# A change to a kernel

A Trainium2 kernel in raw Bass. Each change is traced through the code before it is run; then its result is given, and at the end why.

## The inputs

From the reference program:

~~~python
kernel_name = 'mk_gnn_resnorm_d4_gnn_r32_2a44a5'
~~~

The reference program's inputs, by name, type and shape:

~~~text
x: float32 [3125, 128]
src: int32 [53125]
dst: int32 [53125]
edge_type_8: int32 [53125]
L0_gnn_message_W: float32 [8, 128, 128]
L0_gnn_message_b: float32 [8, 128]
L0_gnn_gru_w_ih: float32 [384, 128]
L0_gnn_gru_w_hh: float32 [384, 128]
L0_gnn_gru_b_ih: float32 [384]
L0_gnn_gru_b_hh: float32 [384]
L1_gnn_W1: float32 [128, 128]
L1_gnn_b1: float32 [128]
L1_gnn_W2: float32 [128, 128]
L1_gnn_b2: float32 [128]
L1_gnn_c1_Wl: float32 [128, 128]
L1_gnn_c1_bl: float32 [128]
L1_gnn_c1_Wr: float32 [128, 128]
L1_gnn_c2_Wl: float32 [128, 128]
L1_gnn_c2_bl: float32 [128]
L1_gnn_c2_Wr: float32 [128, 128]
L2_gnn_weight: float32 [8, 128, 128]
L2_gnn_self_loop_weight: float32 [128, 128]
L2_gnn_bias: float32 [128]
L3_gnn_W: float32 [128, 128]
L3_gnn_att: float32 [4, 64]
L3_gnn_bias: float32 [128]
~~~

## The kernel

This version passes the check below. Parts that the changes do not touch are left out, as marked.

~~~python
import concourse.bass as bass
from concourse import mybir
from concourse.alu_op_type import AluOpType as ALU
from contextlib import ExitStack
F32 = mybir.dt.float32
BF16 = mybir.dt.bfloat16
I32 = mybir.dt.int32
ACT = mybir.ActivationFunctionType
AX = mybir.AxisListType
ds = bass.ds
P = 128
NODES, EDGES, FEAT, TYPES = 3125, 53125, 128, 8
HEADS, HEAD_F = 4, 32
TILES = -(-NODES // P)
PADN = TILES * P
FULL = NODES // P
# ... lines 17 to 32 stand in the diff
AW = 132
TROW = FEAT + HEADS + 6
FAR = 2.0 ** 100
EPS = 1e-5
# ... lines 37 to 62 stand in the diff
        def sb(name, shape, dt=F32):
            return ctx.enter_context(nc.sbuf_tensor(name, shape, dt))
        def sem(name):
            return ctx.enter_context(nc.semaphore(name))
        typed_table = nc.dram_tensor("typed_table", (PADN * TYPES, FEAT), F32, kind="Internal").ap()
        node_table = nc.dram_tensor("node_table", (PADN, FEAT), F32, kind="Internal").ap()
# ... lines 69 to 75 stand in the diff
        hT = sb("hT", [P, PADN])
        rows = sb("rows", [P, TILES * TROW])
        acc = sb("acc", [P, (TILES + 1) * AW])
        work = sb("work", [P, GROUP * TYPES * FEAT])
        typed_out = work[:, :].rearrange("p (j n) -> p j n", j=GROUP)
# ... lines 81 to 92 left out
        identf = sb("identf", [P, P])
# ... lines 94 to 100 left out
        lane = sb("lane", [P, P])
        laneb = sb("laneb", [P, P], BF16)
# ... lines 103 to 113 left out
        e_zero = sb("e_zero", [P, PER])
        rowtot = sb("rowtot", [P, TILES + 1])
        bk = sb("bk", [P, 12, TILES + 1])
        bki = sb("bki", [P, 4, TILES + 1], I32)
        bad = sb("bad", [P, 2])
# ... lines 119 to 136 stand in the diff
        ohm = sb("ohm", [P, SLOTS, HALVES, P], BF16)
        ohT = sb("ohT", [P, SLOTS, HALVES, P])
        aT = sb("aT", [12, SLOTS, HALVES, P], BF16)
        cm = sb("cm", [P, SLOTS, 12])
        lg = sb("lg", [P, SLOTS, 3, HALVES, HEADS])
# ... lines 142 to 151 left out
        den = sb("den", [P, TILES, HEADS])
        spl = sb("spl", [P, 2, TILES, HEADS])
        loaded_x, loaded_w, loaded_e = sem("loaded_x"), sem("loaded_w"), sem("loaded_e")
        pool_seq, const_ready = sem("pool_seq"), sem("const_ready")
        dve_seq, dve_pace = sem("dve_seq"), sem("dve_pace")
# ... lines 157 to 165 stand in the diff
        pace = sem("pace")
        typed_done = [sem(f"typed_done{k}") for k in range(2)]
        typed_evac = [sem(f"typed_evac{k}") for k in range(2)]
        typed_written = [[sem(f"typed_written{k}_{j}") for j in range(GROUP)] for k in range(2)]
        table_written = {k: sem(f"table_written{k}") for k in (1, 2, 4,)}
        arrived = [sem(f"arrived{b}") for b in range(SLOTS)]
        ix_ready = sem("ix_ready")
        oh_ready = sem("oh_ready")
        product = sem("product")
        acc_done = sem("acc_done")
# ... lines 176 to 189 left out
        std_ready = [sem(f"std_ready{k}") for k in range(5)]
# ... lines 191 to 197 stand in the diff
        block = ctx.enter_context(nc.Block())
# ... lines 199 to 201 left out
        def region(r, width=GW):
            return PS[:, 1024 * r:1024 * r + width]
        def bank(b, n=512, p=P):
            return PS[0:p, 512 * b:512 * b + n]
# ... lines 206 to 247 left out
        def _(pool):
            steps = [0]
            def link(ins):
                steps[0] += 1
                ins.then_inc(pool_seq, 1)
                pool.wait_ge(pool_seq, steps[0])
# ... lines 254 to 263 left out
            link(pool.affine_select(out=ident4[:, :, :], in_=ident4[:, :, :], compare_op=ALU.not_equal, fill=FAR,
                                    base=0, pattern=[[0, HEADS], [-1, P]], channel_multiplier=1))
            link(pool.memset(onesf[:, :], 1.0))
            link(pool.affine_select(out=below[:, :], in_=onesf[:, :], compare_op=ALU.is_gt, fill=0.0,
                                    base=0, pattern=[[1, P]], channel_multiplier=-1))
            link(pool.memset(headsel[:, :, :], 1.0))
            link(pool.affine_select(out=headsel[:, :, :], in_=headsel[:, :, :], compare_op=ALU.is_ge, fill=0.0,
                                    base=0, pattern=[[-3, HEADS], [0, P]], channel_multiplier=1))
            link(pool.affine_select(out=headsel[:, :, :], in_=headsel[:, :, :], compare_op=ALU.is_ge, fill=0.0,
                                    base=2, pattern=[[3, HEADS], [0, P]], channel_multiplier=-1))
# ... lines 274 to 280 stand in the diff
            pool.wait_ge(code_ready, 1)
            pool.wait_ge(order_known, 1)
            disorder = pool.value_load(flag[0:1, 0:1], min_val=0, max_val=1)
            with pool.If(disorder > 0):
                pool.wait_ge(place_ready, 1)
                with pool.Fori(0, PER) as t:
# ... lines 287 to 291 left out
                    pool.indirect_dma_start(list_code, bass.IndirectOffsetOnAxis(ap=scat[:, 0:1], axis=0),
                                            scat[:, 1:2], None).then_inc(scattered, 16)
                    pool.indirect_dma_start(list_dst, bass.IndirectOffsetOnAxis(ap=scat[:, 0:1], axis=0),
                                            scat[:, 2:3], None).then_inc(scattered, 16)
                    pool.wait_ge(scattered, t * 32 + 32)
                    pool.sem_inc(pace, 1)
            with pool.Else():
                pool.dma_start(list_code.rearrange("(p t) a -> p (t a)", t=PER), e_code[:, :]).then_inc(scattered, 16)
# ... lines 300 to 332 stand in the diff
                act.dma_start(wraw[:, n, :], w).then_inc(loaded_w, 16)
# ... lines 334 to 355 left out
            def typed(k):
                def unit(i, j, half, first):
                    u = 2 * j + half
                    act.wait_ge(typed_done[k], i * (2 * GROUP) + u + 1)
                    if not first and half == 0:
                        act.wait_ge(typed_written[k][j], i * 16)
                    act.activation(typed_out[:, j, 512 * half:512 * half + 512], bank(u % 5), ACT.Copy).then_inc(typed_evac[k], 1)
                for j in range(GROUP):
                    for half in range(2):
                        unit(0, j, half, True)
                with act.Fori(1, GROUPS) as i:
                    for j in range(GROUP):
# ... lines 368 to 388 stand in the diff
                act.wait_ge(gates_done, i * 4 + 1)
# ... lines 390 to 395 left out
                act.wait_ge(x_again[0], i + 1)
# ... lines 397 to 403 stand in the diff
                act.wait_ge(linear_done[1], i + 1)
# ... lines 405 to 411 stand in the diff
                act.wait_ge(linear_done[2], i + 1)
                act.activation(cT[:, :], region(1), ACT.Relu, bias=bcol[:, B_C2:B_C2 + 1]).then_inc(hidden_T[2], 1)
                norm(2, i)
# ... lines 415 to 421 stand in the diff
                norm(3, i)
                act.wait_ge(x_again[3], i + 1)
                act.activation(xT[:, ds(i * GW, GW)], region(2), ACT.Copy).then_inc(x_T[3], 1)
            def beat(at):
                w = at(LEAD + LAG_EXP)
                if w.within():
                    act.wait_ge(logits, w.count())
                    act.activation(rescale[:, w.slot, :], dm[:, w.slot, :], ACT.Exp)
                    act.activation(wm[:, w.slot, :, :, HEAD_F], wd[:, w.slot, :, :], ACT.Exp).then_inc(weights, 1)
                u = at(0)
# ... lines 432 to 438 stand in the diff
                    act.activation(oh[:, o.slot, :, :], ohm[:, o.slot, :, :], ACT.Copy, bias=1.0).then_inc(oh_float, 1)
                t = at(LEAD + LAG_TURN)
                if t.within():
# ... lines 442 to 448 stand in the diff
        def _(pe):
            def turn_group(r, source, i):
                for j in range(GROUP):
                    last = pe.transpose(PS[:, 1024 * r + j * P:1024 * r + (j + 1) * P],
                                        source(i, j), identf[:, :])
# ... lines 454 to 483 left out
            def typed(k, w):
                def unit(i, j, half, first):
# ... lines 486 to 490 left out
                    if k == 0:
                        last = pe.matmul(bank(u % 5), onesb[:, :], L0b_parts[:, 512 * half:512 * half + 512], start=False, stop=True)
                    last.then_inc(typed_done[k], 1)
# ... lines 494 to 499 left out
            pe.wait_ge(xT_ready, GROUPS)
# ... lines 501 to 528 stand in the diff
                linear(1, [(wT[:, IH, :], whole(mT)), (wT[:, HH, :], of(xT, i))]).then_inc(gates_done, 1)
# ... lines 530 to 538 left out
                pe.wait_ge(hidden_T[0], i + 1)
# ... lines 540 to 546 stand in the diff
                pe.wait_ge(agg_T[1], i + 1)
# ... lines 548 to 550 left out
                pe.wait_ge(hidden2_T[1], i + 1)
# ... lines 552 to 558 stand in the diff
                pe.wait_ge(agg_T[2], i + 1)
# ... lines 560 to 564 left out
                pe.wait_ge(x_T[2], i + 1)
# ... lines 566 to 572 stand in the diff
                    last = pe.matmul(PS[:, j * P:(j + 1) * P], acc[:, ds(i * (GROUP * AW) + j * AW, P)], identf[:, :],
                                     start=False, stop=True)
                last.then_inc(linear_done[3], 1)
# ... lines 576 to 580 left out
                WA = FEAT + 2 * HEADS
# ... lines 582 to 586 left out
            def beat(at):
# ... lines 588 to 606 left out
                if m.within():
# ... lines 608 to 610 left out
                    for half in range(HALVES):
                        b = 1 + 2 * (m.slot % 2) + half
                        pe.matmul(bank(b), ohm[:, m.slot, half, :], ident4[:, :, :].rearrange("p h e -> p (h e)"), start=True, stop=True)
                        for h in range(HEADS):
                            last = pe.matmul(PS[:, 512 * b + h * P:512 * b + (h + 1) * P], headsel[:, h, :], aT[:, m.slot, half, :],
                                             start=False, stop=True, skip_group_check=True)
                    last.then_inc(masked, 1)
                t = at(LAG_TURN)
                if t.within():
# ... lines 620 to 633 stand in the diff
            def link(ins):
                steps[0] += 1
                ins.then_inc(dve_seq, 1)
                dve.wait_ge(dve_seq, steps[0])
# ... lines 638 to 660 left out
            for b in range(TILES + 1):
                link(dve.tensor_scalar(e_f[:, :], e_g[:, :], float(b), None, ALU.is_equal))
                ins = dve.tensor_reduce(rowtot[:, b:b + 1], e_f[:, :], AX.X, ALU.add)
                if b < TILES:
                    link(ins)
            ins.then_inc(rowtot_ready, 1)
# ... lines 667 to 672 stand in the diff
            link(dve.tensor_tensor_scan(bk[:, END, :], bk[:, CNT, :], bk[:, ZERO, :], 0.0, ALU.add, ALU.add))
            link(dve.tensor_tensor(bk[:, START, :], bk[:, END, :], bk[:, CNT, :], ALU.subtract))
            link(dve.tensor_tensor(base[:, :], bank(7, TILES + 1), bk[:, START, :], ALU.add))
# ... lines 676 to 707 stand in the diff
                dve.memset(e_zero[:, :], 0.0).then_inc(sort_seq, 1)
                dve.wait_ge(sort_seq, 2)
                with dve.Fori(0, TILES + 1) as b:
                    dve.tensor_scalar(e_f[:, :], e_g[:, :], lane[:, ds(b, 1)], None, ALU.is_equal).then_inc(sort_seq, 1)
                    dve.wait_ge(sort_seq, b * 4 + 3)
                    dve.tensor_tensor_scan(e_cum[:, :], e_f[:, :], e_zero[:, :], 0.0, ALU.add, ALU.add).then_inc(sort_seq, 1)
                    dve.wait_ge(sort_seq, b * 4 + 4)
                    dve.scalar_tensor_tensor(out=e_cum[:, :], in0=e_cum[:, :], scalar=base[:, ds(b, 1)], in1=e_f[:, :],
                                             op0=ALU.add, op1=ALU.mult).then_inc(sort_seq, 1)
                    dve.wait_ge(sort_seq, b * 4 + 5)
                    dve.tensor_tensor(e_pos[:, :], e_pos[:, :], e_cum[:, :], ALU.add).then_inc(sort_seq, 1)
                    dve.wait_ge(sort_seq, b * 4 + 6)
                dve.memset(bad[:, 1:2], 0.0).then_inc(place_ready, 1)
            with dve.Else():
                dve.memset(bad[:, 1:2], 0.0).then_inc(place_ready, 1)
# ... lines 723 to 752 stand in the diff
                def beat(at):
                    now, add = at(0), at(3)
                    if now.within():
                        one_hot(k, now)
                    if add.within():
                        tile = tile_of(add)
                        dve.wait_ge(product, add.count(0, k))
                        if add.after(1):
# ... lines 761 to 767 stand in the diff
                def begin(self, i):
                    self.i, self.n = i, 0
                def __call__(self, ins):
                    self.n += 1
                    ins.then_inc(self.s, 1)
# ... lines 773 to 775 left out
            def norm(k, i, seq, source, target):
# ... lines 777 to 780 left out
                for j in range(GROUP):
                    ins = dve.bn_aggr(mv[:, j, :], stats[:, j, :])
                ins.then_inc(var_ready[k], 1)
                dve.wait_ge(std_ready[k], i + 1)
                seq(dve.reciprocal(rs[:, :], sd[:, :]))
                for j in range(GROUP):
                    ins = dve.tensor_scalar(target(i, j), source(j), mv[:, j, 0:1], rs[:, j:j + 1], ALU.subtract, ALU.mult)
                return ins
# ... lines 789 to 795 stand in the diff
            seq = Seq(sem("dve_gru"), 6)
            with dve.Fori(0, GROUPS) as i:
                seq.begin(i)
                cols = ds(i * GW, GW)
# ... lines 800 to 812 left out
                norm(0, i, seq, lambda j: PS[:, 1024 + j * P:1024 + (j + 1) * P], new_x).then_inc(x_ready[0], 1)
                dve.wait_ge(rows_turned_back[0], i + 1)
                dve.tensor_copy(rows[:, cols], region(0)).then_inc(rows_ready[0], 1)
                seq.end()
            def mean(k, i):
                dve.tensor_tensor(mn[:, :].rearrange("p (j d) -> p j d", d=P),
                                  acc[:, ds(i * (GROUP * AW), GROUP * AW)].rearrange("p (j a) -> p j a", a=AW)[:, :, 0:P],
# ... lines 820 to 832 stand in the diff
                mean(2, i)
                dve.wait_ge(hidden_T[2], i + 1)
                dve.tensor_tensor(u1[:, :], xT[:, ds(i * GW, GW)], cT[:, :], ALU.add).then_inc(y_T[2], 1)
                dve.wait_ge(y_turned[2], i + 1)
# ... lines 837 to 843 stand in the diff
                seq.begin(i)
                dve.wait_ge(hidden_T[3], i + 1)
                dve.tensor_tensor(u1[:, :], xT[:, ds(i * GW, GW)], cT[:, :], ALU.add).then_inc(y_T[3], 1)
                dve.wait_ge(y_turned[3], i + 1)
                norm(3, i, seq, lambda j: PS[:, 1024 + j * P:1024 + (j + 1) * P], new_x).then_inc(x_ready[3], 1)
                dve.wait_ge(rows_turned_back[3], i + 1)
                WA = FEAT + 2 * HEADS
# ... lines 851 to 876 left out
            def beat(at):
# ... lines 878 to 926 left out
                if do_m:
                    dve.wait_ge(max_step, m.n * 5 + 5)
                    dve.tensor_scalar(here[:, 4:8], bm[:, s, 4:8], 1.0, None, ALU.mult).then_inc(max_kept, 1)
                if do_a:
                    dve.wait_ge(rescaled, a.count())
                    dve.wait_ge(product, a.count(0, 4))
                    dve.tensor_tensor(sums_here, sums_here, bank(6 + a.slot % 2, AW), ALU.add).then_inc(acc_done, 1)
                if do_w:
                    dve.wait_ge(weights, w.count())
# ... lines 936 to 943 stand in the diff
            seq = Seq(sem("dve_out"), 5)
            with dve.Fori(0, GROUPS) as i:
                seq.begin(i)
                here = acc[:, ds(i * (GROUP * AW), GROUP * AW)].rearrange("p (q f) -> p q f", f=HEAD_F + 1)
# ... lines 948 to 976 left out
~~~

## The check

Each version is built for the chip and then run in the instruction-level simulator with its race detector on. The run must end, and the outputs must be finite and agree with the reference within bounds. A version can fail by a data race, a semaphore race, a deadlock, NaN or inf, wrong values, a read of memory that it has not written, or a refusal by the build. The simulator fills memory that was never written with NaN and refuses most reads of bytes that still belong to an earlier tile.

## Change 1, to the kernel above

~~~diff
--- before.py
+++ after.py
@@ -17,16 +17,11 @@
 LASTN = NODES - FULL * P
 HALVES = 2
 UNIT = HALVES * P
-ROWS = -(-EDGES // UNIT)
-PADE = ROWS * UNIT
+PADE = -(-EDGES // UNIT) * UNIT
 PER = PADE // P
 LASTP = EDGES - (P - 1) * PER
-UNITS = ROWS + TILES - 1
-UJ = 2
-UQ = UNITS // UJ
-P_BITS, UNIT_BITS, TYPE_BITS = P.bit_length() - 1, UNIT.bit_length() - 1, TYPES.bit_length() - 1
+P_BITS, TYPE_BITS = P.bit_length() - 1, TYPES.bit_length() - 1
 SLOTS = 8
-TURNS = UNITS // SLOTS
 GROUP = 5
 GROUPS = TILES // GROUP
 GW = GROUP * P
@@ -37,26 +32,40 @@
 LAG_TURN, LAG_MASK, LAG_MAX, LAG_SPREAD, LAG_LOGIT, LAG_EXP, LAG_WEIGHT, LAG_SUM, LAG_ADD = 0, 1, 2, 3, 3, 4, 4, 5, 6
 LAG_LAST = 6
 LEAD = 3
-assert UQ * UJ == UNITS and TURNS * SLOTS == UNITS and GROUPS * GROUP == TILES and 0 < LASTP <= PER
+class Cut:
+    def __init__(self, halves, uj):
+        self.halves, self.edges = halves, halves * P
+        self.bits = self.edges.bit_length() - 1
+        self.rows = PADE // self.edges
+        self.units = self.rows + TILES - 1
+        self.turns = self.units // SLOTS
+        self.uj, self.uq = uj, self.units // uj
+        assert self.uq * uj == self.units and self.uq <= P and self.turns * SLOTS == self.units
+CHUNKS = Cut(1, 4)
+PAIRS = Cut(HALVES, 2)
+assert GROUPS * GROUP == TILES and 0 < LASTP <= PER
 class Unit:
-    def __init__(self, turn, at):
+    def __init__(self, cut, turn, at):
+        self.cut = cut
         self.n = turn * SLOTS + at
         self.slot = at % SLOTS
         self.round = turn + at // SLOTS
     def count(self, more=0, k=0):
-        return self.n + (1 + more + k * UNITS)
+        return self.n + (1 + more + k * CHUNKS.units)
+    def gathered(self, k):
+        return self.round * (16 * self.cut.halves) + (self.cut.halves + k * CHUNKS.turns) * 16
     def within(self):
-        return not isinstance(self.n, int) or 0 <= self.n < UNITS
+        return not isinstance(self.n, int) or 0 <= self.n < self.cut.units
     def after(self, n):
         return not isinstance(self.n, int) or self.n >= n
-def over_units(eng, step, lag):
+def over_units(eng, cut, step, lag):
     for b in range(SLOTS):
-        step(lambda delay: Unit(0, b - delay))
-    with eng.Fori(1, TURNS) as turn:
+        step(lambda delay: Unit(cut, 0, b - delay))
+    with eng.Fori(1, cut.turns) as turn:
         for b in range(SLOTS):
-            step(lambda delay: Unit(turn, b - delay))
+            step(lambda delay: Unit(cut, turn, b - delay))
     for b in range(lag):
-        step(lambda delay: Unit(TURNS, b - delay))
+        step(lambda delay: Unit(cut, cut.turns, b - delay))
 def build(nc, x, src, dst, etype, L0W, L0b, w_ih, w_hh, b_ih, b_hh, W1, b1, W2, b2, c1l, c1b, c1r,
           c2l, c2b, c2r, L2W, L2S, L2b, L3W, L3a, L3b, out):
     with ExitStack() as ctx:
@@ -69,7 +78,7 @@
         gat_table = nc.dram_tensor("gat_table", (PADN, TROW), F32, kind="Internal").ap()
         list_code = nc.dram_tensor("list_code", (PADE, 1), I32, kind="Internal").ap()
         list_dst = nc.dram_tensor("list_dst", (PADE, 1), I32, kind="Internal").ap()
-        unit_tiles = nc.dram_tensor("unit_tiles", (UNITS, 1), I32, kind="Internal").ap()
+        unit_tiles = {cut: nc.dram_tensor(f"unit_tiles{cut.halves}", (cut.units, 1), I32, kind="Internal").ap() for cut in (CHUNKS, PAIRS)}
         PS = ctx.enter_context(nc.psum_tensor("PS", [P, 8 * 512], F32))
         xn = sb("xn", [P, PADN])
         xT = sb("xT", [P, PADN])
@@ -119,18 +128,20 @@
         flag = sb("flag", [P, 1], I32)
         base = sb("base", [P, TILES + 1])
         scat = sb("scat", [P, 3], I32)
-        pr = sb("pr", [UQ, 6, UJ])
-        prc = sb("prc", [UQ, UJ, TILES])
-        prd = sb("prd", [UQ, UJ, TILES])
-        unit_no = sb("unit_no", [UQ, UJ], I32)
-        unit_row = sb("unit_row", [UQ, UJ], I32)
-        unit_tile = sb("unit_tile", [UQ, UJ], I32)
-        got_i = sb("got_i", [UQ, 2 * UJ, UNIT], I32)
-        got_f = sb("got_f", [UQ, 2 * UJ, UNIT])
-        chunk_code = sb("chunk_code", [P, HALVES, UNITS], I32)
-        chunk_src = sb("chunk_src", [P, HALVES, UNITS], I32)
-        chunk_dst = sb("chunk_dst", [P, HALVES, UNITS])
-        tile_at = sb("tile_at", [1, UNITS], I32)
+        def of_cut(name, shape, dt=F32):
+            return {cut: sb(f"{name}{cut.halves}", shape(cut), dt) for cut in (CHUNKS, PAIRS)}
+        pr = of_cut("pr", lambda c: [c.uq, 3, c.uj])
+        prc = of_cut("prc", lambda c: [c.uq, c.uj, TILES])
+        prd = of_cut("prd", lambda c: [c.uq, c.uj, TILES])
+        unit_no = of_cut("unit_no", lambda c: [c.uq, c.uj], I32)
+        unit_row = of_cut("unit_row", lambda c: [c.uq, c.uj], I32)
+        unit_tile = of_cut("unit_tile", lambda c: [c.uq, c.uj], I32)
+        got_i = of_cut("got_i", lambda c: [c.uq, 2 * c.uj, c.edges], I32)
+        got_f = of_cut("got_f", lambda c: [c.uq, 2 * c.uj, c.edges])
+        unit_code = sb("unit_code", [P, 1, CHUNKS.units], I32)
+        unit_src = of_cut("unit_src", lambda c: [P, c.halves, c.units], I32)
+        unit_dst = of_cut("unit_dst", lambda c: [P, c.halves, c.units])
+        tile_at = of_cut("tile_at", lambda c: [1, c.units], I32)
         ix = sb("ix", [P, SLOTS, HALVES], I32)
         g = sb("g", [P, SLOTS, HALVES, TROW])
         oh = sb("oh", [P, SLOTS, HALVES, P])
@@ -157,9 +168,10 @@
         code_ready, order_known = sem("code_ready"), sem("order_known")
         bucket_sums, bucket_base, bad_sum = sem("bucket_sums"), sem("bucket_base"), sem("bad_sum")
         rowtot_ready, bad_ready = sem("rowtot_ready"), sem("bad_ready")
-        place_ready, scattered, list_ready = sem("place_ready"), sem("scattered"), sem("list_ready")
+        place_ready, scattered = sem("place_ready"), sem("scattered")
         units_ready, unit_dma = sem("units_ready"), sem("unit_dma")
-        rows_got, rows_float, rows_turned, chunks_ready = sem("rows_got"), sem("rows_float"), sem("rows_turned"), sem("chunks_ready")
+        rows_got = {cut: sem(f"rows_got{cut.halves}") for cut in (CHUNKS, PAIRS)}
+        rows_float, rows_turned, lists_ready = sem("rows_float"), sem("rows_turned"), sem("lists_ready")
         weights_turned, weights_ready, att_zeroed = sem("weights_turned"), sem("weights_ready"), sem("att_zeroed")
         tiles_loaded, sort_seq, bias_split, oh_float = sem("tiles_loaded"), sem("sort_seq"), sem("bias_split"), sem("oh_float")
         x_padded, x_turned, xT_ready = sem("x_padded"), sem("x_turned"), sem("xT_ready")
@@ -191,7 +203,7 @@
         x_ready = [sem(f"x_ready{k}") for k in range(5)]
         x_again = {k: sem(f"x_again{k}") for k in (0, 2, 3,)}
         x_T = {k: sem(f"x_T{k}") for k in (0, 2, 3,)}
-        gat_rows, gat_state = sem("gat_rows"), sem("gat_state")
+        gat_rows = sem("gat_rows")
         turned, turned_sb, masked, seg_max = sem("turned"), sem("turned_sb"), sem("masked"), sem("seg_max")
         spread, logits, weights, weighted = sem("spread"), sem("logits"), sem("weights"), sem("weighted")
         out_rows, out_written = sem("out_rows"), sem("out_written")
@@ -274,7 +286,8 @@
             link(pool.iota(lane_i[:, :], pattern=[[1, P]], base=0, channel_multiplier=0))
             link(pool.tensor_copy(lane[:, :], lane_i[:, :]))
             link(pool.tensor_copy(laneb[:, :], lane_i[:, :]))
-            link(pool.iota(unit_no[:, :], pattern=[[UQ, UJ]], base=0, channel_multiplier=1))
+            for cut in (CHUNKS, PAIRS):
+                link(pool.iota(unit_no[cut][:, :], pattern=[[cut.uq, cut.uj]], base=0, channel_multiplier=1))
             link(pool.memset(epst[:, :], EPS))
             link(pool.memset(onesb[:, :], 1.0))
             pool.memset(g[:, :, :, :], 1.0).then_inc(const_ready, 1)
@@ -300,33 +313,37 @@
                 pool.dma_start(list_dst.rearrange("(p t) a -> p (t a)", t=PER), e_dst[:, :]).then_inc(scattered, 16)
                 pool.wait_ge(scattered, 32)
                 pool.sem_inc(pace, 1)
-            pool.wait_ge(units_ready, 1)
-            code_rows = list_code.rearrange("(r e) a -> r (e a)", e=UNIT)
-            dst_rows = list_dst.rearrange("(r e) a -> r (e a)", e=UNIT)
-            for j in range(UJ):
-                where = bass.IndirectOffsetOnAxis(ap=unit_row[:, j:j + 1], axis=0)
-                pool.indirect_dma_start(got_i[:, j, :], None, code_rows, where).then_inc(rows_got, 16)
-                pool.indirect_dma_start(got_i[:, UJ + j, :], None, dst_rows, where).then_inc(rows_got, 16)
-            pool.dma_start(unit_tiles.rearrange("(j p) a -> p (j a)", p=UQ), unit_tile[:, :], allow_slow_non_contiguous=True).then_inc(unit_dma, 16)
-            pool.wait_ge(unit_dma, 16)
-            pool.dma_start(tile_at[:, :], unit_tiles.rearrange("n a -> a n")).then_inc(tiles_loaded, 16)
-            def gathers(k, table, width, written, total):
+            for at, cut in enumerate((CHUNKS, PAIRS)):
+                pool.wait_ge(units_ready, at + 1)
+                pool.sem_inc(pace, 1)
+                code_rows = list_code.rearrange("(r e) a -> r (e a)", e=cut.edges)
+                dst_rows = list_dst.rearrange("(r e) a -> r (e a)", e=cut.edges)
+                for j in range(cut.uj):
+                    where = bass.IndirectOffsetOnAxis(ap=unit_row[cut][:, j:j + 1], axis=0)
+                    pool.indirect_dma_start(got_i[cut][:, j, :], None, code_rows, where).then_inc(rows_got[cut], 16)
+                    pool.indirect_dma_start(got_i[cut][:, cut.uj + j, :], None, dst_rows, where).then_inc(rows_got[cut], 16)
+                pool.dma_start(unit_tiles[cut].rearrange("(j p) a -> p (j a)", p=cut.uq), unit_tile[cut][:, :],
+                               allow_slow_non_contiguous=True).then_inc(unit_dma, 16)
+            pool.wait_ge(unit_dma, 32)
+            for cut in (CHUNKS, PAIRS):
+                pool.dma_start(tile_at[cut][:, :], unit_tiles[cut].rearrange("n a -> a n")).then_inc(tiles_loaded, 16)
+            def gathers(k, cut, table, width, written, total):
                 for s in written:
                     pool.wait_ge(s, total)
                 def beat(u):
                     u = u(0)
                     pool.wait_ge(ix_ready, u.count(0, k))
                     pool.sem_inc(pace, 1)
-                    for half in range(HALVES):
+                    for half in range(cut.halves):
                         pool.indirect_dma_start(g[:, u.slot, half, 0:width], None, table,
                                                 bass.IndirectOffsetOnAxis(ap=ix[:, u.slot, half:half + 1], axis=0))\
                             .then_inc(arrived[u.slot], 16)
-                over_units(pool, beat, 0)
-            gathers(0, typed_table, FEAT, typed_written[0], 16 * GROUPS)
-            gathers(1, node_table, FEAT, [table_written[1]], 16 * GROUPS)
-            gathers(2, node_table, FEAT, [table_written[2]], 16 * GROUPS)
-            gathers(3, typed_table, FEAT, typed_written[1], 16 * GROUPS)
-            gathers(4, gat_table, TROW, [table_written[4]], 16)
+                over_units(pool, cut, beat, 0)
+            gathers(0, CHUNKS, typed_table, FEAT, typed_written[0], 16 * GROUPS)
+            gathers(1, CHUNKS, node_table, FEAT, [table_written[1]], 16 * GROUPS)
+            gathers(2, CHUNKS, node_table, FEAT, [table_written[2]], 16 * GROUPS)
+            gathers(3, CHUNKS, typed_table, FEAT, typed_written[1], 16 * GROUPS)
+            gathers(4, PAIRS, gat_table, TROW, [table_written[4]], 16)
         @block.scalar
         def _(act):
             for n, w in ((W1i, W1), (W2i, W2), (C1L, c1l), (C1R, c1r), (C2L, c2l), (C2R, c2r), (L3i, L3W)):
@@ -368,21 +385,23 @@
                         for half in range(2):
                             unit(i, j, half, False)
             typed(0)
-            act.wait_ge(rows_turned, 1)
-            act.activation(chunk_code[:, :, :].rearrange("p a u -> p (a u)"), bank(0, HALVES * UNITS), ACT.Copy).then_inc(chunks_ready, 1)
-            act.activation(chunk_dst[:, :, :].rearrange("p a u -> p (a u)"), bank(1, HALVES * UNITS), ACT.Copy).then_inc(chunks_ready, 1)
+            for at, (cut, codes) in enumerate(((CHUNKS, unit_code), (PAIRS, unit_src[PAIRS]))):
+                act.wait_ge(rows_turned, at + 1)
+                for q, cols in enumerate((codes, unit_dst[cut])):
+                    act.activation(cols[:, :, :].rearrange("p a u -> p (a u)"), bank(2 * at + q, cut.halves * cut.units), ACT.Copy)\
+                        .then_inc(lists_ready, 1)
             def columns(k, cols):
                 def beat(u):
                     u = u(0)
                     if u.after(SLOTS):
                         act.wait_ge(product, u.count(-SLOTS, k))
-                    act.activation(ix[:, u.slot, :], cols[:, :, ds(u.n, 1)].rearrange("p a b -> p (a b)"), ACT.Copy).then_inc(ix_ready, 1)
-                over_units(act, beat, 0)
+                    act.activation(ix[:, u.slot, 0:1], cols[:, 0, ds(u.n, 1)], ACT.Copy).then_inc(ix_ready, 1)
+                over_units(act, CHUNKS, beat, 0)
             def norm(k, i):
                 act.wait_ge(var_ready[k], i + 1)
                 act.activation(sd[:, :], mv[:, :, 1], ACT.Sqrt, bias=epst[:, 0:1]).then_inc(std_ready[k], 1)
-            act.wait_ge(chunks_ready, 3)
-            columns(0, chunk_code)
+            act.wait_ge(lists_ready, 5)
+            columns(0, unit_code)
             with act.Fori(0, GROUPS) as i:
                 act.wait_ge(agg_turned[0], i + 1)
                 act.activation(mT[:, :], region(0), ACT.Copy).then_inc(agg_T[0], 1)
@@ -397,7 +416,7 @@
                 act.activation(xT[:, ds(i * GW, GW)], region(2), ACT.Copy).then_inc(x_T[0], 1)
                 act.wait_ge(linear_done[0], i + 1)
                 act.activation(hT[:, ds(i * GW, GW)], region(3), ACT.Relu, bias=bcol[:, B1:B1 + 1]).then_inc(hidden_T[0], 1)
-            columns(1, chunk_src)
+            columns(1, unit_src[CHUNKS])
             with act.Fori(0, GROUPS) as i:
                 act.wait_ge(agg_turned[1], i + 1)
                 act.activation(mT[:, :], region(0), ACT.Copy).then_inc(agg_T[1], 1)
@@ -405,7 +424,7 @@
                 act.activation(cT[:, :], region(1), ACT.Relu, bias=bcol[:, B_C1:B_C1 + 1]).then_inc(hidden_T[1], 1)
                 act.wait_ge(linear2_done[1], i + 1)
                 act.activation(hT[:, ds(i * GW, GW)], region(2), ACT.Relu, bias=bcol[:, B2:B2 + 1]).then_inc(hidden2_T[1], 1)
-            columns(2, chunk_src)
+            columns(2, unit_src[CHUNKS])
             with act.Fori(0, GROUPS) as i:
                 act.wait_ge(agg_turned[2], i + 1)
                 act.activation(mT[:, :], region(0), ACT.Copy).then_inc(agg_T[2], 1)
@@ -415,7 +434,7 @@
                 act.wait_ge(x_again[2], i + 1)
                 act.activation(xT[:, ds(i * GW, GW)], region(3), ACT.Copy).then_inc(x_T[2], 1)
             typed(1)
-            columns(3, chunk_code)
+            columns(3, unit_code)
             with act.Fori(0, GROUPS) as i:
                 act.wait_ge(linear_done[3], i + 1)
                 act.activation(cT[:, :], region(0), ACT.Relu, bias=bcol[:, B_L2:B_L2 + 1]).then_inc(hidden_T[3], 1)
@@ -432,7 +451,7 @@
                 if u.within():
                     if u.after(SLOTS):
                         act.wait_ge(weighted, u.count(-SLOTS))
-                    act.activation(ix[:, u.slot, :], chunk_src[:, :, ds(u.n, 1)].rearrange("p a b -> p (a b)"), ACT.Copy).then_inc(ix_ready, 1)
+                    act.activation(ix[:, u.slot, :], unit_src[PAIRS][:, :, ds(u.n, 1)].rearrange("p a b -> p (a b)"), ACT.Copy).then_inc(ix_ready, 1)
                 o = at(LEAD)
                 if o.within():
                     act.wait_ge(oh_ready, o.count(0, 4))
@@ -442,7 +461,7 @@
                     act.wait_ge(turned, t.count())
                     act.activation(ohT[:, t.slot, :, :].rearrange("p a e -> p (a e)"), bank(0, UNIT), ACT.Identity, bias=onesf[:, 0:1])
                     act.activation(aT[:, t.slot, :, :].rearrange("p a e -> p (a e)"), PS[0:12, UNIT:2 * UNIT], ACT.Copy).then_inc(turned_sb, 1)
-            over_units(act, beat, LEAD + LAG_LAST)
+            over_units(act, PAIRS, beat, LEAD + LAG_LAST)
             with act.Fori(0, GROUPS) as i:
                 norm(4, i)
         @block.tensor
@@ -501,28 +520,28 @@
             pe.wait_ge(bias_split, 1)
             typed(0, L0W_sb)
             pe.wait_ge(typed_evac[0], 10 * GROUPS)
-            pe.wait_ge(rows_float, 1)
-            for q in range(2):
-                for half in range(HALVES):
-                    for j in range(UJ):
-                        at = 512 * q + half * UNITS + j * UQ
-                        last = pe.transpose(PS[:, at:at + UQ], got_f[:, q * UJ + j, half * P:(half + 1) * P], identf[0:UQ, 0:UQ])
-            last.then_inc(rows_turned, 1)
-            pe.wait_ge(chunks_ready, 2)
+            for at, cut in enumerate((CHUNKS, PAIRS)):
+                pe.wait_ge(rows_float, at + 1)
+                for q in range(2):
+                    for half in range(cut.halves):
+                        for j in range(cut.uj):
+                            col = 512 * (2 * at + q) + half * cut.units + j * cut.uq
+                            last = pe.transpose(PS[:, col:col + cut.uq], got_f[cut][:, q * cut.uj + j, half * P:(half + 1) * P],
+                                                identf[0:cut.uq, 0:cut.uq])
+                last.then_inc(rows_turned, 1)
+            pe.wait_ge(lists_ready, 4)
             def sums(k, width):
                 def beat(u):
                     u = u(0)
                     pe.wait_ge(oh_ready, u.count(0, k))
                     if u.after(4):
                         pe.wait_ge(acc_done, u.count(-4, k))
-                    pe.wait_ge(arrived[u.slot], (u.round + (1 + k * TURNS)) * (16 * HALVES))
-                    for half in range(HALVES):
-                        last = pe.matmul(bank(u.slot % 4, width), oh[:, u.slot, half, :], g[:, u.slot, half, 0:width],
-                                         start=(half == 0), stop=(half == HALVES - 1))
-                    last.then_inc(product, 1)
-                over_units(pe, beat, 0)
+                    pe.wait_ge(arrived[u.slot], u.gathered(k))
+                    pe.matmul(bank(u.slot % 4, width), oh[:, u.slot, 0, :], g[:, u.slot, 0, 0:width],
+                              start=True, stop=True).then_inc(product, 1)
+                over_units(pe, CHUNKS, beat, 0)
             sums(0, FEAT + 1)
-            pe.wait_ge(acc_done, 1 * UNITS)
+            pe.wait_ge(acc_done, 1 * CHUNKS.units)
             for i in range(GROUPS):
                 turn_group(0, lambda i, j: acc[:, ds(i * (GROUP * AW) + j * AW, P)], i).then_inc(agg_turned[0], 1)
                 pe.wait_ge(agg_T[0], i + 1)
@@ -540,7 +559,7 @@
                 turn_group(0, lambda i, j: hT[:, ds(i * GW + j * P, P)], i).then_inc(rows_turned_back[0], 1)
                 pe.wait_ge(rows_ready[0], i + 1)
             sums(1, FEAT)
-            pe.wait_ge(acc_done, 2 * UNITS)
+            pe.wait_ge(acc_done, 2 * CHUNKS.units)
             for i in range(GROUPS):
                 pe.wait_ge(mean_ready[1], i + 1)
                 turn_group(0, lambda i, j: mn[:, j * P:(j + 1) * P], i).then_inc(agg_turned[1], 1)
@@ -552,7 +571,7 @@
                 turn_group(3, lambda i, j: hT[:, ds(i * GW + j * P, P)], i).then_inc(rows_turned_back[1], 1)
                 pe.wait_ge(rows_ready[1], i + 1)
             sums(2, FEAT)
-            pe.wait_ge(acc_done, 3 * UNITS)
+            pe.wait_ge(acc_done, 3 * CHUNKS.units)
             for i in range(GROUPS):
                 pe.wait_ge(mean_ready[2], i + 1)
                 turn_group(0, lambda i, j: mn[:, j * P:(j + 1) * P], i).then_inc(agg_turned[2], 1)
@@ -566,7 +585,7 @@
             typed(1, L2W_sb)
             pe.wait_ge(typed_evac[1], 10 * GROUPS)
             sums(3, FEAT)
-            pe.wait_ge(acc_done, 4 * UNITS)
+            pe.wait_ge(acc_done, 4 * CHUNKS.units)
             for i in range(GROUPS):
                 for j in range(GROUP):
                     pe.matmul(PS[:, j * P:(j + 1) * P], selfw[:, :], xT[:, ds(i * GW + j * P, P)], start=True, stop=False)
@@ -620,14 +639,14 @@
                     pe.wait_ge(oh_ready, t.count(0, 4))
                     if t.after(1):
                         pe.wait_ge(turned_sb, t.count(-1))
-                    pe.wait_ge(arrived[t.slot], (t.round + (1 + 4 * TURNS)) * (16 * HALVES))
+                    pe.wait_ge(arrived[t.slot], t.gathered(4))
                     for half in range(HALVES):
                         pe.matmul(PS[:, half * P:(half + 1) * P], ohm[:, t.slot, half, :], identb[:, :], start=True, stop=True)
                     for half in range(HALVES):
                         last = pe.matmul(PS[0:12, UNIT + half * P:UNIT + (half + 1) * P],
                                          g[:, t.slot, half, FEAT + HEADS:TROW].bitcast(BF16), identb[:, :], start=True, stop=True)
                     last.then_inc(turned, 1)
-            over_units(pe, beat, LAG_LAST)
+            over_units(pe, PAIRS, beat, LAG_LAST)
         @block.vector
         def _(dve):
             steps = [0]
@@ -667,6 +686,33 @@
             dve.wait_ge(bad_sum, 1)
             dve.tensor_scalar(flag[:, :], bank(5, 1), 1.0, None, ALU.min).then_inc(order_known, 1)
             CNT, END, START, FIRST, LAST, NUM, PEND, PSTART, SHIFT, HAS, ZERO = range(11)
+            NO, TILE, ROW = range(3)
+            def units_of(cut):
+                link(dve.tensor_single_scalar(bki[:, 2, :], bki[:, 0, :], cut.bits, ALU.arith_shift_right))
+                link(dve.tensor_single_scalar(bki[:, 3, :], bki[:, 1, :], cut.bits, ALU.arith_shift_right))
+                link(dve.tensor_copy(bk[:, FIRST, :], bki[:, 2, :]))
+                link(dve.tensor_copy(bk[:, LAST, :], bki[:, 3, :]))
+                link(dve.tensor_scalar(bk[:, HAS, :], bk[:, CNT, :], 1.0, None, ALU.min))
+                link(dve.tensor_tensor(bk[:, NUM, :], bk[:, LAST, :], bk[:, FIRST, :], ALU.subtract))
+                link(dve.scalar_tensor_tensor(out=bk[:, NUM, :], in0=bk[:, NUM, :], scalar=1.0, in1=bk[:, HAS, :],
+                                              op0=ALU.add, op1=ALU.mult))
+                link(dve.tensor_tensor_scan(bk[:, PEND, :], bk[:, NUM, :], bk[:, ZERO, :], 0.0, ALU.add, ALU.add))
+                link(dve.tensor_tensor(bk[:, PSTART, :], bk[:, PEND, :], bk[:, NUM, :], ALU.subtract))
+                link(dve.tensor_tensor(bk[:, SHIFT, :], bk[:, FIRST, :], bk[:, PSTART, :], ALU.subtract))
+                link(dve.tensor_copy(pr[cut][:, NO, :], unit_no[cut][:, :]))
+                shape = [cut.uq, cut.uj, TILES]
+                def per_tile(ap):
+                    return ap.unsqueeze(1).broadcast_to(shape)
+                def per_unit(ap):
+                    return ap.unsqueeze(2).broadcast_to(shape)
+                link(dve.tensor_tensor(prc[cut][:, :, :], per_unit(pr[cut][:, NO, :]), per_tile(bk[0:cut.uq, PEND, 0:TILES]), ALU.is_ge))
+                link(dve.tensor_reduce(pr[cut][:, TILE, :], prc[cut][:, :, :], AX.X, ALU.add))
+                link(dve.tensor_tensor(prd[cut][:, :, :], per_unit(pr[cut][:, TILE, :]), per_tile(lane[0:cut.uq, 0:TILES]), ALU.is_equal))
+                link(dve.tensor_tensor(prd[cut][:, :, :], prd[cut][:, :, :], per_tile(bk[0:cut.uq, SHIFT, 0:TILES]), ALU.mult))
+                link(dve.tensor_reduce(pr[cut][:, ROW, :], prd[cut][:, :, :], AX.X, ALU.add))
+                link(dve.tensor_tensor(pr[cut][:, ROW, :], pr[cut][:, ROW, :], pr[cut][:, NO, :], ALU.add))
+                link(dve.tensor_copy(unit_tile[cut][:, :], pr[cut][:, TILE, :]))
+                return dve.tensor_scalar(unit_row[cut][:, :], pr[cut][:, ROW, :], float(cut.rows - 1), None, ALU.min)
             dve.wait_ge(bucket_base, 1)
             link(dve.tensor_copy(bk[:, CNT, :], bank(6, TILES + 1)))
             link(dve.memset(bk[:, ZERO, :], 0.0))
@@ -676,32 +722,8 @@
             link(dve.tensor_scalar(base[:, :], base[:, :], -1.0, None, ALU.add))
             link(dve.tensor_copy(bki[:, 0, :], bk[:, START, :]))
             link(dve.tensor_scalar(bki[:, 1, :], bk[:, END, :], -1.0, 0.0, ALU.add, ALU.max))
-            link(dve.tensor_single_scalar(bki[:, 2, :], bki[:, 0, :], UNIT_BITS, ALU.arith_shift_right))
-            link(dve.tensor_single_scalar(bki[:, 3, :], bki[:, 1, :], UNIT_BITS, ALU.arith_shift_right))
-            link(dve.tensor_copy(bk[:, FIRST, :], bki[:, 2, :]))
-            link(dve.tensor_copy(bk[:, LAST, :], bki[:, 3, :]))
-            link(dve.tensor_scalar(bk[:, HAS, :], bk[:, CNT, :], 1.0, None, ALU.min))
-            link(dve.tensor_tensor(bk[:, NUM, :], bk[:, LAST, :], bk[:, FIRST, :], ALU.subtract))
-            link(dve.scalar_tensor_tensor(out=bk[:, NUM, :], in0=bk[:, NUM, :], scalar=1.0, in1=bk[:, HAS, :],
-                                          op0=ALU.add, op1=ALU.mult))
-            link(dve.tensor_tensor_scan(bk[:, PEND, :], bk[:, NUM, :], bk[:, ZERO, :], 0.0, ALU.add, ALU.add))
-            link(dve.tensor_tensor(bk[:, PSTART, :], bk[:, PEND, :], bk[:, NUM, :], ALU.subtract))
-            link(dve.tensor_tensor(bk[:, SHIFT, :], bk[:, FIRST, :], bk[:, PSTART, :], ALU.subtract))
-            NO, TILE, ROW = range(3)
-            link(dve.tensor_copy(pr[:, NO, :], unit_no[:, :]))
-            shape = [UQ, UJ, TILES]
-            def per_tile(ap):
-                return ap.unsqueeze(1).broadcast_to(shape)
-            def per_unit(ap):
-                return ap.unsqueeze(2).broadcast_to(shape)
-            link(dve.tensor_tensor(prc[:, :, :], per_unit(pr[:, NO, :]), per_tile(bk[0:UQ, PEND, 0:TILES]), ALU.is_ge))
-            link(dve.tensor_reduce(pr[:, TILE, :], prc[:, :, :], AX.X, ALU.add))
-            link(dve.tensor_tensor(prd[:, :, :], per_unit(pr[:, TILE, :]), per_tile(lane[0:UQ, 0:TILES]), ALU.is_equal))
-            link(dve.tensor_tensor(prd[:, :, :], prd[:, :, :], per_tile(bk[0:UQ, SHIFT, 0:TILES]), ALU.mult))
-            link(dve.tensor_reduce(pr[:, ROW, :], prd[:, :, :], AX.X, ALU.add))
-            link(dve.tensor_tensor(pr[:, ROW, :], pr[:, ROW, :], pr[:, NO, :], ALU.add))
-            link(dve.tensor_copy(unit_tile[:, :], pr[:, TILE, :]))
-            dve.tensor_scalar(unit_row[:, :], pr[:, ROW, :], float(ROWS - 1), None, ALU.min).then_inc(units_ready, 1)
+            for cut in (CHUNKS, PAIRS):
+                units_of(cut).then_inc(units_ready, 1)
             disorder = dve.value_load(flag[0:1, 0:1], min_val=0, max_val=1)
             with dve.If(disorder > 0):
                 dve.memset(e_pos[:, :], 0.0).then_inc(sort_seq, 1)
@@ -723,30 +745,31 @@
             dve.wait_ge(loaded_w, 16 * 29)
             link(dve.tensor_tensor(bcol[:, B_R:B_R + 1], bcol[:, B_IH:B_IH + 1], bcol[:, B_HH:B_HH + 1], ALU.add))
             link(dve.tensor_tensor(bcol[:, B_Z:B_Z + 1], bcol[:, B_IH + 1:B_IH + 2], bcol[:, B_HH + 1:B_HH + 2], ALU.add))
-            dve.wait_ge(rows_got, 16 * 2 * UJ)
-            link(dve.tensor_copy(got_f[:, 0:UJ, :], got_i[:, 0:UJ, :]))
-            link(dve.tensor_scalar(pr[:, TILE, :], pr[:, TILE, :], float(-P), None, ALU.mult))
-            for j in range(UJ):
-                ins = dve.tensor_scalar(got_f[:, UJ + j, :], got_i[:, UJ + j, :], pr[:, TILE, j:j + 1], None, ALU.add)
-            ins.then_inc(rows_float, 1)
-            dve.wait_ge(chunks_ready, 2)
-            dve.tensor_single_scalar(chunk_src[:, :, :], chunk_code[:, :, :], TYPE_BITS, ALU.arith_shift_right).then_inc(chunks_ready, 1)
-            dve.wait_ge(tiles_loaded, 16)
+            for cut in (CHUNKS, PAIRS):
+                dve.wait_ge(rows_got[cut], 16 * 2 * cut.uj)
+                if cut is PAIRS:
+                    link(dve.tensor_single_scalar(got_i[cut][:, 0:cut.uj, :], got_i[cut][:, 0:cut.uj, :], TYPE_BITS, ALU.arith_shift_right))
+                link(dve.tensor_copy(got_f[cut][:, 0:cut.uj, :], got_i[cut][:, 0:cut.uj, :]))
+                link(dve.tensor_scalar(pr[cut][:, TILE, :], pr[cut][:, TILE, :], float(-P), None, ALU.mult))
+                for j in range(cut.uj):
+                    ins = dve.tensor_scalar(got_f[cut][:, cut.uj + j, :], got_i[cut][:, cut.uj + j, :], pr[cut][:, TILE, j:j + 1], None, ALU.add)
+                ins.then_inc(rows_float, 1)
+            dve.wait_ge(lists_ready, 4)
+            dve.tensor_single_scalar(unit_src[CHUNKS][:, :, :], unit_code[:, :, :], TYPE_BITS, ALU.arith_shift_right).then_inc(lists_ready, 1)
+            dve.wait_ge(tiles_loaded, 32)
             def one_hot(k, u):
                 if u.after(SLOTS):
                     dve.wait_ge(product, u.count(-SLOTS, k))
-                for half in range(HALVES):
-                    last = dve.tensor_scalar(oh[:, u.slot, half, :], lane[:, :], chunk_dst[:, half, ds(u.n, 1)], None, ALU.is_equal)
-                last.then_inc(oh_ready, 1)
+                dve.tensor_scalar(oh[:, u.slot, 0, :], lane[:, :], unit_dst[CHUNKS][:, 0, ds(u.n, 1)], None, ALU.is_equal).then_inc(oh_ready, 1)
             def one_hot_less_one(u):
                 if u.after(SLOTS):
                     dve.wait_ge(product, u.count(-SLOTS, 4))
                 for half in range(HALVES):
-                    last = dve.tensor_scalar(ohm[:, u.slot, half, :], laneb[:, :], chunk_dst[:, half, ds(u.n, 1)], 1.0,
+                    last = dve.tensor_scalar(ohm[:, u.slot, half, :], laneb[:, :], unit_dst[PAIRS][:, half, ds(u.n, 1)], 1.0,
                                              ALU.is_equal, ALU.subtract)
                 last.then_inc(oh_ready, 1)
             def tile_of(u):
-                return dve.value_load(tile_at[0:1, ds(u.n, 1)], min_val=0, max_val=TILES)
+                return dve.value_load(tile_at[u.cut][0:1, ds(u.n, 1)], min_val=0, max_val=TILES)
             def sums(k, width):
                 dve.memset(acc[:, :], 0.0).then_inc(acc_zero, 1)
                 dve.wait_ge(acc_zero, k + 1)
@@ -761,7 +784,7 @@
                             dve.wait_ge(acc_done, add.count(-1, k))
                         dve.tensor_tensor(acc_cols(tile, width), acc_cols(tile, width), bank(add.slot % 4, width),
                                           ALU.add).then_inc(acc_done, 1)
-                over_units(dve, beat, 3)
+                over_units(dve, CHUNKS, beat, 3)
             class Seq:
                 def __init__(self, s, per):
                     self.s, self.per, self.i, self.n = s, per, 0, 0
@@ -789,7 +812,7 @@
             def new_x(i, j):
                 return xn[:, ds(i * GW + j * P, P)]
             sums(0, FEAT + 1)
-            dve.wait_ge(acc_done, 1 * UNITS)
+            dve.wait_ge(acc_done, 1 * CHUNKS.units)
             degree = acc[:, :].rearrange("p (t a) -> p t a", a=AW)[:, 0:TILES, FEAT]
             link(dve.tensor_scalar(rdeg[:, :], degree, 1.0, None, ALU.max))
             link(dve.reciprocal(rdeg[:, :], rdeg[:, :]))
@@ -820,13 +843,13 @@
                                   rdeg[:, ds(i * GROUP, GROUP)].unsqueeze(2).broadcast_to([P, GROUP, P]), ALU.mult)\
                     .then_inc(mean_ready[k], 1)
             sums(1, FEAT)
-            dve.wait_ge(acc_done, 2 * UNITS)
+            dve.wait_ge(acc_done, 2 * CHUNKS.units)
             with dve.Fori(0, GROUPS) as i:
                 mean(1, i)
                 dve.wait_ge(rows_turned_back[1], i + 1)
                 dve.tensor_copy(rows[:, ds(i * GW, GW)], region(3)).then_inc(rows_ready[1], 1)
             sums(2, FEAT)
-            dve.wait_ge(acc_done, 3 * UNITS)
+            dve.wait_ge(acc_done, 3 * CHUNKS.units)
             seq = Seq(sem("dve_sage"), 2)
             with dve.Fori(0, GROUPS) as i:
                 seq.begin(i)
@@ -837,7 +860,7 @@
                 norm(2, i, seq, lambda j: PS[:, 2048 + j * P:2048 + (j + 1) * P], new_x).then_inc(x_ready[2], 1)
                 seq.end()
             sums(3, FEAT)
-            dve.wait_ge(acc_done, 4 * UNITS)
+            dve.wait_ge(acc_done, 4 * CHUNKS.units)
             seq = Seq(sem("dve_rel"), 2)
             rows_t = rows[:, :].rearrange("p (t d) -> p t d", d=TROW)
             with dve.Fori(0, GROUPS) as i:
@@ -936,8 +959,8 @@
                     dve.tensor_tensor(wm[:, w.slot, :, :, 0:HEAD_F], g[:, w.slot, :, 0:FEAT].rearrange("p a (h f) -> p a h f", h=HEADS),
                                       wm[:, w.slot, :, :, HEAD_F:HEAD_F + 1].broadcast_to([P, HALVES, HEADS, HEAD_F]), ALU.mult)\
                         .then_inc(weighted, 1)
-            over_units(dve, beat, LAG_LAST)
-            dve.wait_ge(acc_done, 5 * UNITS)
+            over_units(dve, PAIRS, beat, LAG_LAST)
+            dve.wait_ge(acc_done, 4 * CHUNKS.units + PAIRS.units)
             accv = acc[:, 0:TILES * AW].rearrange("p (t h f) -> p t h f", t=TILES, h=HEADS)
             link(dve.tensor_scalar(den[:, :, :], accv[:, :, :, HEAD_F], 1e-10, None, ALU.max))
             link(dve.reciprocal(den[:, :, :], den[:, :, :]))
~~~

### Trace

**Step 1. Hunks in order.**
- Constants: `Cut(1, 4)` and `Cut(HALVES, 2)` replace `ROWS`, `UNITS`, `UJ`, `UQ`, `TURNS`. `Unit` and `over_units` take a cut, and `gathered(k)` is new.
- DRAM: `unit_tiles` becomes two tensors.
- SBUF: `pr`, `prc`, `prd`, `unit_no/row/tile`, `got_i/f`, `unit_src`, `unit_dst` and `tile_at` exist per cut. `unit_code` exists for CHUNKS only.
- Semaphores: `rows_got` is one per cut, `lists_ready` replaces `chunks_ready`, and `list_ready` and `gat_state` go.
- Pool: two iotas, row fetches per cut, `unit_dma` to 32, `tiles_loaded` to 32, and `gathers` with a cut.
- Scalar: four evacuations from banks 0 to 3. `columns` fills one index column.
- Tensor: transposes into banks 0 to 3, and one matmul per chunk in `sums`.
- Vector: `units_of(cut)` runs twice. There is a source shift on `got_i[PAIRS]`, one one-hot per chunk, and final waits in new unit counts.

**Step 2. Constants.** TILES = 25 and PADE = 208·256 = 53248. CHUNKS: edges 128, bits 7, rows 416, units 440, turns 55, uq 110. PAIRS: edges 256, bits 8, rows 208, units 232, turns 29, uq 116. The checks 110·4 = 440, 116·2 = 232, 55·8 = 440 and 29·8 = 232 all hold, and both uq are at most 128. The assert passes.

**Step 3. Do semaphore counts meet across phases of different length?** `count` adds `k * CHUNKS.units`. Phases 0 to 3 each add 440 to `product`, `ix_ready`, `oh_ready` and `acc_done`, so phase 4 starts from 1760 and `count(0, 4)` of unit 0 is 1761. The last wait is 1760 + 232 = 1992, written as `4 * CHUNKS.units + PAIRS.units`. For `arrived`, a slot receives 55·16 = 880 per chunk phase. `gathered(0)` at round 0 is 16 and at round 54 is 880; `gathered(1)` at round 0 is 16 + 880. In phase 4 round 0 gives (2 + 220)·16 = 3552 = 3520 + 32, and round 28 gives 3552 + 896 = 4448 = 3520 + 29·32. Each value is the full total issued to that slot, so no partial DMA count satisfies it.

**Step 4. Loop edges.** In `sums` on vector, lag 3: head b=3 adds unit 0, turn 1 b=0 adds unit 5, and the tail b=0..2 has n = 440 + b − 3 = 437..439. Tail `at(0)` gives 440 and up, which `within` rejects. PE unit u waits `acc_done` ≥ u−3, and vector writes one-hot u before waiting for product u−3. At u=4 PE needs 1 add, done at b=3 after product 1. There is no cycle.

**Step 5. `units_of` twice over the shared `bk`, `bki`.** The first call ends in an unlinked `tensor_scalar` reading `pr[CHUNKS]` and writing `unit_row[CHUNKS]`. The second call begins by writing `bki[:, 2, :]`, which is disjoint. START, END and CNT are not overwritten; FIRST through HAS are recomputed from them, each through `link`. `pr` has three rows for NO, TILE, ROW, and only those are used. The later write of `pr[cut][:, TILE, :]` sits behind `rows_got[cut]`, which follows Pool's `units_ready` wait.

**Step 6. Chunk semantics.** The iota gives n = j·110 + p. A unit past PEND of tile 24 has TILE 25, SHIFT sum 0 and ROW = n, clamped to 415. Its sum goes to the spare tile of `acc`, which is 26 tiles wide. At most 416 + 24 units are needed, so 440 suffice. A row straddling two tiles appears in both, and `dst − 128·tile` selects its own edges. Empty tiles have HAS = 0, hence NUM = 0.

**Step 7. Pool fetches.** `units_ready` ≥ 1 then ≥ 2 come from vector alone, in its FIFO order, before its `If`, so a Pool waiting there is not waited on by vector. CHUNKS issues 8 gathers for 128 counts, matching `16 * 2 * cut.uj`; PAIRS issues 4 for 64. Separate semaphores keep them from filling each other. `unit_dma` is waited at its total of 32 before the read-back from DRAM, as the Trainium skill asks under DMA: a dependent DMA waits for the full count. `tiles_loaded` totals 32, waited as 32.

**Step 8. Can the banks collide?** PE writes banks 0, 1 for CHUNKS (last column 3·110 + 110 = 440) and 2, 3 for PAIRS (232 + 116 + 116 = 464), both within 512. Scalar reads 0, 1 only after `rows_turned` 1, while PE may be in 2, 3; these are other banks. Earlier typed data in banks 0 to 4 is drained by `typed_evac[0]`. `sums(0)` reuses the banks only after `pe.wait_ge(lists_ready, 4)`, meaning all four evacuations.

**Step 9. New names and first reads.** `unit_code`, `unit_dst[CHUNKS]`, `unit_src[PAIRS]` and `unit_dst[PAIRS]` are written by scalar, counts 1 to 4. `unit_src[CHUNKS]` is written by vector after 4, giving 5, and scalar waits 5. The fifth increment cannot precede the four, so neither wait is ambiguous. `unit_src[PAIRS]` holds sources because `got_i[PAIRS]` is shifted by TYPE_BITS as int32 before conversion, linked. The values stay far below 2^24, so fp32 is exact. The shift is in place over exactly the same elements, after `rows_got[PAIRS]`.

**Step 10. Stale halves?** In chunk phases `ix[..., 0:1]`, `g[..., 0, ...]` and `oh[..., 0, :]` are written and read. In phase 0 width 129 reads column 128 of `g`, still 1.0 from the memset, since gathers fill 0:128. In phase 4 both `ix` columns, both `g` halves and both `ohm` halves are filled before use, and `oh` is written from the whole `ohm`. Reuse of a `g` slot follows `ix_ready`, itself behind `product` minus 8; `oh` waits on the same product. The matmul has `start=True, stop=True`, so no partial sum is carried over.

**Step 11. Space and unseen lines.** The listed buffers go from 15160 to 29408 bytes per partition, up about 14 KB. The whole sum cannot be formed, as many allocations are left out. Printed large ones (three of 12800, 13800, 13728, 20480, 8832, 8192, 8192, 4096, 4096) plus the new ones come to about 149 KB, leaving some room below 208 KiB. Semaphores fall by one net. Whether a left-out line uses `list_ready` or `gat_state` is not shown; no printed line does.

**Step 12. Weighing.** No printed line gives a fault. The riskiest new access is PE's reuse of banks 0 to 3 after the four list evacuations, closed by `pe.wait_ge(lists_ready, 4)`; next comes the mixed `arrived` count, closed by `gathered`. The residual doubt is SBUF space. The forecast is a pass.

Verdict before the run: it passes the check (chance of passing: 84 in 100).

### Result

The version passed the check.

## Why change 1 passed

A near version failed with a semaphore race:

~~~text
SemaphoreRace: DVE (I-3990) waits for semaphore $119 rows_got >= 128, which can be met by Pool (I-355) (incremented it to 16), Pool (I-358) (incremented it to 32), Pool (I-361) (incremented it to 48), Pool (I-364) (incremented it to 64), Pool (I-367) (incremented it to 80), Pool (I-370) (incremented it to 96), Pool (I-373) (incremented it to 112), Pool (I-376) (incremented it to 128) and also by Pool (I-367) (incremented it to 80), Pool (I-370) (incremented it to 96), Pool (I-373) (incremented it to 112), Pool (I-376) (incremented it to 128), Pool (I-382) (incremented it to 144), Pool (I-385) (incremented it to 160), Pool (I-388) (incremented it to 176), Pool (I-391) (incremented it to 192): [cut]
~~~

From that version to this one (the hunks that bear on the fault; one other is left out):

~~~diff
--- before.py
+++ after.py
@@ -169,7 +169,8 @@
         bucket_sums, bucket_base, bad_sum = sem("bucket_sums"), sem("bucket_base"), sem("bad_sum")
         rowtot_ready, bad_ready = sem("rowtot_ready"), sem("bad_ready")
-        place_ready, scattered, list_ready = sem("place_ready"), sem("scattered"), sem("list_ready")
+        place_ready, scattered = sem("place_ready"), sem("scattered")
         units_ready, unit_dma = sem("units_ready"), sem("unit_dma")
-        rows_got, rows_float, rows_turned, lists_ready = sem("rows_got"), sem("rows_float"), sem("rows_turned"), sem("lists_ready")
+        rows_got = {cut: sem(f"rows_got{cut.halves}") for cut in (CHUNKS, PAIRS)}
+        rows_float, rows_turned, lists_ready = sem("rows_float"), sem("rows_turned"), sem("lists_ready")
         weights_turned, weights_ready, att_zeroed = sem("weights_turned"), sem("weights_ready"), sem("att_zeroed")
         tiles_loaded, sort_seq, bias_split, oh_float = sem("tiles_loaded"), sem("sort_seq"), sem("bias_split"), sem("oh_float")
@@ -320,6 +321,6 @@
                 for j in range(cut.uj):
                     where = bass.IndirectOffsetOnAxis(ap=unit_row[cut][:, j:j + 1], axis=0)
-                    pool.indirect_dma_start(got_i[cut][:, j, :], None, code_rows, where).then_inc(rows_got, 16)
-                    pool.indirect_dma_start(got_i[cut][:, cut.uj + j, :], None, dst_rows, where).then_inc(rows_got, 16)
+                    pool.indirect_dma_start(got_i[cut][:, j, :], None, code_rows, where).then_inc(rows_got[cut], 16)
+                    pool.indirect_dma_start(got_i[cut][:, cut.uj + j, :], None, dst_rows, where).then_inc(rows_got[cut], 16)
                 pool.dma_start(unit_tiles[cut].rearrange("(j p) a -> p (j a)", p=cut.uq), unit_tile[cut][:, :],
                                allow_slow_non_contiguous=True).then_inc(unit_dma, 16)
@@ -745,6 +746,6 @@
             link(dve.tensor_tensor(bcol[:, B_R:B_R + 1], bcol[:, B_IH:B_IH + 1], bcol[:, B_HH:B_HH + 1], ALU.add))
             link(dve.tensor_tensor(bcol[:, B_Z:B_Z + 1], bcol[:, B_IH + 1:B_IH + 2], bcol[:, B_HH + 1:B_HH + 2], ALU.add))
-            for cut, arrived_rows in ((CHUNKS, CHUNKS.uj), (PAIRS, CHUNKS.uj + PAIRS.uj)):
-                dve.wait_ge(rows_got, 16 * 2 * arrived_rows)
+            for cut in (CHUNKS, PAIRS):
+                dve.wait_ge(rows_got[cut], 16 * 2 * cut.uj)
                 if cut is PAIRS:
                     link(dve.tensor_single_scalar(got_i[cut][:, 0:cut.uj, :], got_i[cut][:, 0:cut.uj, :], TYPE_BITS, ALU.arith_shift_right))
~~~

The easiest place to break is the vector wait before reading `got_i[CHUNKS]`. Pool issues eight row gathers for `CHUNKS`, then four for `PAIRS`. `pool.wait_ge(units_ready, at + 1)` does not hold the second batch back until the first has landed.

In the near version both batches incremented one `rows_got`, and vector waited first for 128. The message names two sets that meet that wait. One is the eight gathers I-355 to I-376. The other is I-367, I-370, I-373 and I-376 with the four later ones, I-382 to I-391, likely the `PAIRS` gathers. With the second set the wait passes while the `CHUNKS` gathers I-355 to I-364 may still be in flight, and `tensor_copy` would read rows that have not landed.

Here `rows_got = {cut: sem(f"rows_got{cut.halves}") for cut in (CHUNKS, PAIRS)}` splits the counter. `dve.wait_ge(rows_got[cut], 16 * 2 * cut.uj)` asks for 128 and 64, each the whole total of its own semaphore, so only one set of increments can meet it. The rule comes from the message and from the Trainium skill on DMA: transfers in flight that share a semaphore can fill each other's count. The damage on a chip is not run.

The trace in hindsight. Step 7 decided it: 8·16 = 128 and 4·16 = 64, with "Separate semaphores keep them from filling each other".

One statement is too wide. Step 10 says `g` reuse follows `ix_ready`, "itself behind `product` minus 8". That holds in phases 0 to 3; in phase 4 the guard is `act.wait_ge(weighted, u.count(-SLOTS))`.

Recounted and right: `gathered(4)` gives 3552 and 4448, the last `acc_done` is 1992, the columns end at 440 and 464, the listed buffers go from 15160 to 29408 bytes, and semaphores fall by one.

The pass settles the doubts of step 11: SBUF space, and whether a left-out line uses `list_ready` or `gat_state`.

To carry over. When a change issues a second batch of DMAs without waiting for the first, check that a wait for the first batch alone is on a semaphore that the second batch does not increment; a partial total on a shared one can be met by later transfers.
